# A change to a kernel

A Trainium2 kernel in raw Bass. Each change is traced through the code before it is run; then its result is given, and at the end why.

## The inputs

The reference program's inputs, by name, type and shape:

~~~text
x: float32 [128, 64, 128]
ctx_1024: float32 [128, 64, 128]
mask_1x1xSxS2_if1: int32 [1, 1, 64, 64]
mask_BxS2_if1: int32 [128, 64]
g_xattn: float32 [4]
g_ffn: float32 [4]
L0_xattn_Wq: float32 [128, 128]
L0_xattn_Wk: float32 [128, 128]
L0_xattn_Wv: float32 [128, 128]
L0_xattn_Wp: float32 [128, 128]
L0_xattn_bp: float32 [128]
L0_ffn_ln_gamma: float32 [128]
L0_ffn_ln_beta: float32 [128]
L0_ffn_router_w: float32 [8, 128]
L0_ffn_gate_up_w: float32 [8, 768, 128]
L0_ffn_down_w: float32 [8, 128, 384]
L0_ffn_shared_gate_up_w: float32 [256, 128]
L0_ffn_shared_down_w: float32 [128, 128]
L1_xattn_Wq: float32 [128, 128]
L1_xattn_bq: float32 [128]
L1_xattn_Wk: float32 [128, 128]
L1_xattn_bk: float32 [128]
L1_xattn_Wv: float32 [128, 128]
L1_xattn_bv: float32 [128]
L1_xattn_Wo: float32 [128, 128]
L1_xattn_bo: float32 [128]
L1_ffn_gate_w: float32 [8, 128]
L1_ffn_gate_b: float32 [8]
L1_ffn_rms_w: float32 [8]
L1_ffn_w1: float32 [8, 128, 256]
L1_ffn_b1: float32 [8, 256]
L1_ffn_w2: float32 [8, 256, 128]
L1_ffn_b2: float32 [8, 128]
L2_xattn_w_q: float32 [128, 128]
L2_xattn_w_k: float32 [128, 128]
L2_xattn_w_v: float32 [128, 128]
L2_xattn_w_o: float32 [128, 128]
L2_ffn_weight: float32 [128, 128]
L2_ffn_bias: float32 [128]
L3_xattn_Wq: float32 [16, 128, 8]
L3_xattn_bq: float32 [16, 8]
L3_xattn_Wk: float32 [16, 128, 8]
L3_xattn_bk: float32 [16, 8]
L3_xattn_Wv: float32 [16, 128, 8]
L3_xattn_bv: float32 [16, 8]
L3_xattn_Wo: float32 [128, 128]
L3_xattn_bo: float32 [128]
L3_ffn_router_w: float32 [8, 128]
L3_ffn_w1: float32 [8, 512, 128]
L3_ffn_b1: float32 [8, 512]
L3_ffn_w2: float32 [8, 128, 512]
L3_ffn_b2: float32 [8, 128]
~~~

## The kernel

This version passes the check below. Parts that the changes do not touch are left out, as marked.

~~~python
from contextlib import ExitStack
import numpy as np
import concourse.bass as bass
from concourse import mybir
F32 = mybir.dt.float32
F16 = mybir.dt.float16
BF16 = mybir.dt.bfloat16
F8 = mybir.dt.float8e4
I32 = mybir.dt.int32
ALU = mybir.AluOpType
ACT = mybir.ActivationFunctionType
AX = mybir.AxisListType.X
P = 128
BATCH, SEQ, D = 128, 64, 128
H, DH = 16, 8
TOK = BATCH * SEQ
TILES = TOK // P
LT = 4
CW = LT * P
CHUNKS = TILES // LT
NP = CHUNKS + 1
NK = CHUNKS + 2
NS = TILES + 2
NT = TILES + 1
PAIRS = H // 2
SLOTS = DH + 1
HW = PAIRS * SLOTS
E = 8
EPS = 1e-5
NEG = 1e30
ATTN_SCALE = 1.0 / float(np.sqrt(np.float32(DH)))
GROUPS = {1: [2 * E]}
K0 = 4
N_CONST = 18
N_INIT = 19
RSTEPS = {1: 13}
REXP = {1: (7,)}
QUSES = [5, 3, 3, 3]
ATT = [0, 1, 3, 5]
FFP = {1: 2, 2: 4}
GT = 8
NG = TILES // GT
REGION = TOK + 256
SLOT = 256
NB = 2 * TOK // SLOT + E
XROWS = E * REGION + SLOT
YROWS = NB * SLOT
HB = {0: 3, 3: 4}
WROW = {0: 1152, 3: 1156}
MSTEPS = {0: 29, 3: 30}
WBUF = 3
def program(nc, a, out):
    xg = nc.dram_tensor("xg", (XROWS, D), F32, kind="Internal").ap()
    yg = nc.dram_tensor("yg", (YROWS, D), F32, kind="Internal").ap()
    with ExitStack() as ctx:
        def sb(name, shape, dt=F32):
            return ctx.enter_context(nc.sbuf_tensor(name, shape, dt))
        def psum(name, width):
            return ctx.enter_context(nc.psum_tensor(name, [P, width], F32))
        sems = {}
        def sem(name):
            sems[name] = ctx.enter_context(nc.semaphore(name))
            return sems[name]
# ... lines 64 to 75 left out
        w_ffn = sb("w_ffn", [P, 4096])
        wg = w_ffn[:, 0:WBUF * 1156].rearrange("p (b n) -> p b n", b=WBUF)
        mh = work[:, 0:2048].rearrange("p (b n) -> p b n", b=2)
        msg = work[:, 2048:3584].rearrange("p (b n) -> p b n", b=2)
# ... lines 80 to 118 left out
        gio = sb("gio", [P, 2, 2 * LT, D])
        xin = sb("xin", [P, WBUF, 2, D])
        ysb = sb("ysb", [P, WBUF, 2, D])
        xgT = sb("xgT", [P, 2, SLOT])
        mst = sb("mst", [P, GT, 6])
        mmv = sb("mmv", [P, GT, 2])
        mrstd = sb("mrstd", [P, 2, GT])
        mlg = sb("mlg", [P, 5, GT * E])
        msel = sb("msel", [P, NG, 2, GT, E], BF16)
        mrk = sb("mrk", [P, 2, GT, E])
        mcol = sb("mcol", [P, 10, GT])
        mask16 = sb("mask16", [P, GT, E], BF16)
        macc = sb("macc", [P, 2, 2, E], BF16)
        mpos = sb("mpos", [P, NG, 2, GT])
        posi = sb("posi", [P, NG, 2, GT], I32)
        gts = sb("gts", [P, NG, 2, GT])
        tri = sb("tri", [P, P])
        tri16 = sb("tri16", [P, P], BF16)
        ones16 = sb("ones16", [P, P], BF16)
        tcon = sb("tcon", [P, 32 + NB + E * E])
        tn = sb("tn", [P, 4, E])
        tj = sb("tj", [1, 5, NB])
        table = sb("table", [1, NB, 2], I32)
        padrow = sb("padrow", [1, E], I32)
        ng = sb("ng", [P, 2, LT])
        wq8 = sb("wq8", [P, 2, D], F8)
        wq16 = sb("wq16", [P, D], BF16)
        bias2 = sb("bias2", [P, D])
        psS = psum("psS", 1024)
        psT = psum("psT", 1024)
        psO = psum("psO", 512)
        psY = psum("psY", 512)
        psX = psum("psX", 512)
        psQ = psum("psQ", 512)
        psU = [psS[:, 0:512], psS[:, 512:1024], psT[:, 0:512], psT[:, 512:1024]]
        psG = [psO, psY]
        psB = [(psS, psO), (psT, psQ)]
        const_in, x_in, ctx_in, kexp_in, v2_in = map(sem, ("const_in", "x_in", "ctx_in", "kexp_in", "v2_in"))
        watt_in, wffn_in, mask_in, out_done, x_rest = map(sem, ("watt_in", "wffn_in", "mask_in", "out_done", "x_rest"))
        init, setup, wq_ok, phase_done = map(sem, ("init", "setup", "wq_ok", "phase_done"))
        ln_mv, ln_eps, ln_rstd, ln_xn = map(sem, ("ln_mv", "ln_eps", "ln_rstd", "ln_xn"))
        xt_ps, xt_sb = map(sem, ("xt_ps", "xt_sb"))
        q_ps, q_ev, rope1, rope2, kt_ok, v32_ok, vhi_ok, vlo_ok = map(
            sem, ("q_ps", "q_ev", "rope1", "rope2", "kt_ok", "v32_ok", "vhi_ok", "vlo_ok"))
        s_ps, s_max, s_sub, p_ok, t_ps, phi_ok, plo_ok, pv_ps, rd_ok, att_ok = map(
            sem, ("s_ps", "s_max", "s_sub", "p_ok", "t_ps", "phi_ok", "plo_ok",
                  "pv_ps", "rd_ok", "att_ok"))
        at_ps, at_sb, y_ps, x_up = map(sem, ("at_ps", "at_sb", "y_ps", "x_up"))
        m_ok = sem("m_ok")
        FF = {}
        for n in (1,):
            FF[n] = {k: sem(f"{k}{n}") for k in ("up_ps", "act_ok", "dn_ps", "g_done", "r_ps", "r_seq", "r_act", "r_exp")}
        MO = {}
        for n in (0, 3):
            MO[n] = {k: sem(f"m_{k}{n}") for k in (
                "mv", "ve", "rstd", "xn", "xt_ps", "xt_sb", "r_ps", "seq", "exp", "rank_ps", "sc_done",
                "cnt_ps", "tab", "yrow", "t_ps", "t_sb", "up_ps", "act_ok", "h_ok", "dn_ps", "y_ok", "y_st",
                "g_in", "c_ok")}
            for k in range(WBUF):
                MO[n][f"xl{k}"] = sem(f"m_xl{k}_{n}")
                MO[n][f"wl{k}"] = sem(f"m_wl{k}_{n}")
            for k in range(2):
                MO[n][f"gi{k}"] = sem(f"m_gi{k}_{n}")
        su_ps, su_act, su_h, sd_ps, su_x = map(sem, ("su_ps", "su_act", "su_h", "sd_ps", "su_x"))
        zero_done, pad_done = map(sem, ("zero_done", "pad_done"))
        q8_ok, q16_ok, f_ps, f16_ok, fb_ok, x_f = map(sem, ("q8_ok", "q16_ok", "f_ps", "f16_ok", "fb_ok", "x_f"))
        CREDITED = [plo_ok, s_sub, t_ps, pv_ps, att_ok, at_ps, at_sb, y_ps, x_up, s_ps,
                    f_ps, f16_ok, fb_ok, q16_ok, x_f]
        for n in FF:
            CREDITED += [FF[n][k] for k in ("dn_ps", "g_done", "act_ok", "up_ps")]
        def val(i, u, per, plus):
            return per * u + plus if i is None else i * (2 * per) + (per * u + plus)
        def barrier(e, n):
            e.drain().then_inc(phase_done, 1)
            e.wait_ge(phase_done, 5 * (n + 1))
        def xs(i, u, t, n=1):
            if i is None:
                return x_sb[:, (u * LT + t) * D:(u * LT + t + n) * D]
            return x_sb[:, bass.ds(i * (2 * CW) + (u * LT + t) * D, n * D)]
        def qbase(lay):
            return NP * sum(QUSES[:lay]) + (lay + 1 if lay else 0)
        def ahead(u, s, by):
            return u + (s + by) // LT, (s + by) % LT
        def v3(ap, n):
            return ap.rearrange("p (a b) -> p a b", a=n)
        block = ctx.enter_context(nc.Block())
        @block.sync
        def _(sp):
            nconst = [0]
            def load(dst, src, s=const_in, **kw):
                sp.dma_start(dst, src, **kw).then_inc(s, 16)
                nconst[0] += s is const_in
            x_tiles = x_sb[:, 0:TILES * D].rearrange("p (t d) -> p t d", d=D)
            x_dram = a["x"].rearrange("(t p) d -> p t d", p=P)
            load(x_tiles[:, 0:LT, :], x_dram[:, 0:LT, :], x_in)
            for dst, name in ((ident, "ident"), (cosk, "cosk"), (sink, "sink"), (cosv, "cosv"), (sinv, "sinv"),
                              (vec, "vec"), (b1, "b1")):
                load(dst[:, :], a[name])
            load(rows[:, :, :], a["rows"])
            load(b2[:, :], a["b2"])
            load(rw[:, :, :], a["rw"])
            load(rbc[:, :, :], a["rbc"].broadcast_to([P, 4, E]))
            load(bias2[:, :], a["L2_bias"].broadcast_to([P, D]))
            load(wqs[:, 0, :], a["L2_w"])
            load(tri[:, :], a["tri"])
            load(tcon[:, :], a["tcon"].broadcast_to([P, 32 + NB + E * E]))
            load(tg[:, :], a["gates"].broadcast_to([P, 8]))
            for b in range(2):
                load(m_int[b * SEQ:(b + 1) * SEQ, 0, :], a["mask_qk"])
            assert nconst[0] == N_CONST
            sp.wait_ge(init, N_INIT)
            def attention(lay):
                load(w_att[:, 0:6 if lay == 0 else 4, :], a[f"watt{lay}"], watt_in)
                def load_ffn():
                    load(w_ffn[:, 0:a[f"wffn{lay}"].shape[1]], a[f"wffn{lay}"], wffn_in, max_dma_last_dim=8192)
                def ctx_load(i, u):
# ... lines 235 to 258 left out
                def masks(i, u):
                    at = slice(u * LT, u * LT + LT) if i is None else bass.ds(sp.snap(i * (2 * LT) + u * LT), LT)
                    sp.wait_ge(m_ok, val(i, u, 1, 1))
                    for b in range(2):
                        src = a["mask_bk"][:, b, at, :]
                        sp.dma_start(m_int[b * SEQ:(b + 1) * SEQ, :, :], src.broadcast_to([SEQ, LT, SEQ])).then_inc(mask_in, 16)
                ctx_load(None, 0)
                sp.wait_ge(ctx_in, 16 * (lay * (NP + 1) + 1))
                ctx_load(None, 1)
                if lay == 0:
                    load(x_tiles[:, LT:, :], x_dram[:, LT:, :], x_rest)
                spread_k(None, 0)
                if lay == 2:
                    masks(None, 0)
                    masks(None, 1)
                spread_v(None, 0)
                spread_k(None, 1)
                if lay in (0, 1):
                    load_ffn()
                with sp.Fori(0, CHUNKS // 2) as i:
                    for u in range(2):
                        spread_v(i, u + 1)
                        ctx_load(i, u + 2)
                        if lay == 2:
                            masks(i, u + 2)
                        spread_k(i, u + 2)
                sp.wait_ge(kexp_in, 16 * H * NK * (lay + 1))
                sp.wait_ge(v2_in, 128 * NP * (lay + 1))
                if lay == 2:
                    sp.wait_ge(mask_in, 32 * NK)
                sp.wait_ge(ctx_in, 16 * (NP + 1) * (lay + 1))
            def experts(lay):
                m = MO[lay]
                sp.wait_ge(m["tab"], 1)
                for x in range(E):
                    row = sp.value_load(padrow[0:1, x:x + 1], min_val=0, max_val=E * REGION - SLOT)
                    sp.dma_start(xg[bass.ds(row, SLOT), :].rearrange("(t p) d -> p t d", p=P),
                                 x_sb[:, TILES * D:(TILES + 2) * D].rearrange("p (t d) -> p t d", d=D)).then_inc(pad_done, 16)
                sp.wait_ge(pad_done, 16 * E * (1 + lay // 3))
                sp.wait_ge(m["sc_done"], 16 * 2 * TILES)
                def rows_in(j):
                    b = j % WBUF
                    if j >= WBUF:
                        sp.wait_ge(m["t_ps"], j - WBUF + 1)
                    row = sp.value_load(table[0:1, j, 0:1], min_val=0, max_val=E * REGION)
                    sp.dma_start(xin[:, b, :, :], xg[bass.ds(row, SLOT), :].rearrange("(t p) d -> p t d", p=P))                        .then_inc(m[f"xl{b}"], 16)
                def weights_in(j):
                    b = j % WBUF
                    if j >= WBUF:
                        sp.wait_ge(m["dn_ps"], j - WBUF + 1)
                        if lay == 3:
                            sp.wait_ge(m["y_ok"], j - WBUF + 1)
                    row = sp.value_load(table[0:1, j, 1:2], min_val=0, max_val=(E - 1) * P)
                    sp.dma_start(wg[:, b, 0:WROW[lay]], a[f"wmoe{lay}"][bass.ds(row, P), :]).then_inc(m[f"wl{b}"], 16)
                def block_out(j):
                    sp.wait_ge(m["y_ok"], j + 1)
                    sp.dma_start(yg[j * SLOT:(j + 1) * SLOT, :].rearrange("(t p) d -> p t d", p=P), ysb[:, j % WBUF, :, :])                        .then_inc(m["y_st"], 16)
                for j in range(WBUF):
                    rows_in(j)
                    weights_in(j)
                for j in range(NB):
                    if j + WBUF < NB:
                        rows_in(j + WBUF)
                    block_out(j)
                    if j + WBUF < NB:
                        weights_in(j + WBUF)
                sp.wait_ge(m["y_st"], 16 * NB)
            def store():
                out_t = out.rearrange("(t p) d -> p t d", p=P)
                for u in range(CHUNKS):
                    sp.wait_ge(MO[3]["c_ok"], u + 1)
                    sp.dma_start(out_t[:, u * LT:(u + 1) * LT, :],
                                 x_sb[:, u * CW:(u + 1) * CW].rearrange("p (t d) -> p t d", d=D)).then_inc(out_done, 16)
                sp.wait_ge(out_done, 16 * CHUNKS)
            attention(0)
            barrier(sp, 0)
            barrier(sp, 1)
            experts(0)
            barrier(sp, 2)
            attention(1)
            barrier(sp, 3)
            barrier(sp, 4)
            attention(2)
            barrier(sp, 5)
            barrier(sp, 6)
            attention(3)
            barrier(sp, 7)
            barrier(sp, 8)
            experts(3)
            barrier(sp, 9)
            store()
        @block.gpsimd
        def _(pool):
            e = pool
            for s in CREDITED:
                e.sem_inc(s, K0)
            n_init = [0]
            def fill(ap, v):
                e.memset(ap, v).then_inc(init, 1)
                n_init[0] += 1
            fill(x_sb[:, TILES * D:], 0.0)
            fill(mhalf[:, :], -0.5)
            fill(ones[:, :], 1.0)
            fill(eps[:, :], EPS)
            fill(eps1[:, :], E * float(np.finfo(np.float32).eps))
            fill(ones16[:, :], 1.0)
            fill(macc[:, :, :, :], 0.0)
            for b in range(2):
                fill(kexp[:, b, :, :], 0.0)
                fill(v2[:, b, :, :, :, :], 0.0)
            e.wait_ge(init, 11)
            for b in range(2):
                for par in range(2):
                    for half in range(2):
                        fill(v2[64 * par:64 * par + 64, b, :, 0, 2 * half + par, 64:72], 1.0)
            assert n_init[0] == N_INIT
            def ln(ph, i, u):
                n = val(i, u, 1, ph * NP + 1)
                e.wait_ge(ln_mv, n)
                e.tensor_tensor(ve[:, :], mv[:, :, 1], eps[:, :], ALU.add).then_inc(ln_eps, 1)
                e.wait_ge(ln_eps, n)
                e.tensor_tensor(rstd[:, :], ve[:, :], mhalf[:, :], ALU.pow).then_inc(ln_rstd, 1)
# ... lines 381 to 396 left out
            def gather(lay, u):
                m = MO[lay]
                if u >= 2:
                    e.wait_ge(m["c_ok"], u - 1)
                for c in range(2):
                    for t in range(LT):
                        e.indirect_dma_start(
                            out=gio[:, u % 2, c * LT + t, :], out_offset=None, in_=yg,
                            in_offset=bass.IndirectOffsetOnAxis(
                                ap=posi[:, u // 2, c, (u % 2) * LT + t:(u % 2) * LT + t + 1], axis=0),
                            bounds_check=YROWS - 1).then_inc(m[f"gi{u % 2}"], 16)
            def attention(lay):
                if lay == 0:
                    rope_k(None, 0)
                if lay == 1:
                    gather(0, 0)
                    gather(0, 1)
                ln(ATT[lay], None, 0)
                if lay == 0:
                    rope_v(None, 0)
                v_low(lay, None, 0)
                if lay == 0:
                    rope_k(None, 1)
                if lay == 1:
                    for u in range(CHUNKS):
                        if u + 2 < CHUNKS:
                            gather(0, u + 2)
                        ln(ATT[lay], None, u + 1)
                        v_low(lay, None, u + 1)
                    return
                with e.Fori(0, CHUNKS // 2) as i:
                    for u in range(2):
                        ln(ATT[lay], i, u + 1)
                        if lay == 0:
                            rope_v(i, u + 1)
                        v_low(lay, i, u + 1)
                        if lay == 0:
                            rope_k(i, u + 2)
            def dispatch(lay):
                m = MO[lay]
                if lay == 0:
                    e.wait_ge(zero_done, 16)
                def norm(g):
                    e.wait_ge(m["mv"], g + 1)
                    if g >= 2:
                        e.wait_ge(m["xn"], g - 1)
                    if lay == 0:
                        e.tensor_scalar(mrstd[:, g % 2, :], mmv[:, :, 1], 1.0 + EPS, EPS * EPS, ALU.mult, ALU.add)\
                            .then_inc(m["ve"], 1)
                    else:
                        e.tensor_scalar(mrstd[:, g % 2, :], mmv[:, :, 1], EPS, None, ALU.add).then_inc(m["ve"], 1)
                    e.wait_ge(m["ve"], g + 1)
                    e.tensor_tensor(mrstd[:, g % 2, :], mrstd[:, g % 2, :],
                                    mhalf[:, 0:1].broadcast_to([P, GT]), ALU.pow).then_inc(m["rstd"], 1)
                def scatter(g):
                    e.wait_ge(m["seq"], MSTEPS[lay] * (g + 1))
                    for c in range(2):
                        for t in range(GT):
                            e.indirect_dma_start(
                                out=xg, out_offset=bass.IndirectOffsetOnAxis(ap=posi[:, g, c, t:t + 1], axis=0),
                                in_=gio[:, g % 2, t, :], in_offset=None, bounds_check=XROWS - 1)\
                                .then_inc(m["sc_done"], 16)
                norm(0)
                for g in range(NG):
                    if g + 1 < NG:
                        norm(g + 1)
                    scatter(g)
            def route1(i, u):
                f = FF[1]
                e.wait_ge(f["r_seq"], val(i, u, RSTEPS[1], 3))
                e.tensor_tensor(rs[:, 1, :], rs[:, 0, :], eps1[:, :], ALU.add).then_inc(f["r_act"], 1)
                e.wait_ge(f["r_act"], val(i, u, 2, 1))
                e.tensor_tensor(rs[:, 2, :], rs[:, 1, :], mhalf[:, :], ALU.pow).then_inc(f["r_act"], 1)
            def feed_forward(lay):
                ln(FFP[lay], None, 0)
                if lay == 1:
                    route1(None, 0)
                with e.Fori(0, CHUNKS // 2) as i:
                    for u in range(2):
                        ln(FFP[lay], i, u + 1)
                        if lay == 1:
                            route1(i, u + 1)
            attention(0)
            barrier(e, 0)
            dispatch(0)
            barrier(e, 1)
            barrier(e, 2)
            attention(1)
            barrier(e, 3)
            feed_forward(1)
            barrier(e, 4)
            attention(2)
            barrier(e, 5)
            feed_forward(2)
            barrier(e, 6)
            attention(3)
            barrier(e, 7)
            dispatch(3)
            barrier(e, 8)
            barrier(e, 9)
            for u in range(CHUNKS):
                gather(3, u)
        @block.scalar
        def _(act):
            e = act
            e.wait_ge(init, N_INIT)
            e.wait_ge(const_in, 16 * N_CONST)
            e.dma_start(xg[E * REGION:, :].rearrange("(t p) d -> p t d", p=P),
                        x_sb[:, TILES * D:(TILES + 2) * D].rearrange("p (t d) -> p t d", d=D)).then_inc(zero_done, 16)
            e.activation(tg[:, :], tg[:, :], ACT.Tanh).then_inc(setup, 1)
            def xt(ph, i, u):
                n = val(i, u, 1, ph * NP + 1)
                e.wait_ge(xt_ps, n)
                if i is not None or u >= 2:
                    if ph in ATT:
                        lay = ATT.index(ph)
                        e.wait_ge(q_ps, val(i, u - 1, QUSES[lay], qbase(lay)))
                    else:
                        e.wait_ge(FF[1]["up_ps"], val(i, u - 1, sum(GROUPS[1]), K0))
                e.activation(xT[:, u % 2, :], psX[:, :], ACT.Copy).then_inc(xt_sb, 1)
            def q_use(lay, i, u, j, dst, done=None, **kw):
                e.wait_ge(q_ps, val(i, u, QUSES[lay], qbase(lay) + j + 1))
                ins = e.activation(dst, psQ[:, :], ACT.Identity, **kw)
                ins.then_inc(q_ev, 1)
                return ins
            def k_out(lay, i, u):
                n0 = lay * NK
                if i is not None or u + n0 > 0:
                    e.wait_ge(kexp_in, val(i, u, 16 * H, 16 * H * n0))
                if i is not None or u >= 2:
                    e.wait_ge(s_ps, val(i, u - 1, LT, K0 + lay * NS))
                kw = {} if lay in (0, 2) else {"bias": vec[:, (1 if lay == 1 else 4):(2 if lay == 1 else 5)]}
                q_use(lay, i, u, 0, kT[:, :], **kw)
                if lay == 0:
                    if i is not None or u > 0:
                        e.wait_ge(v32_ok, val(i, u, 1, 0))
                    q_use(lay, i, u, 1, kv_rot[:, :])
            def v_out(lay, i, u):
                n0 = lay * NP
                if i is not None or u + n0 > 0:
                    e.wait_ge(vlo_ok, val(i, u, 1, n0))
                j = 2 if lay == 0 else 1
                q_use(lay, i, u, j, v32[:, :])
                if lay == 0:
                    e.wait_ge(kt_ok, val(i, u, 1, 1))
                    q_use(lay, i, u, j + 1, kv_rot[:, :])
            def v_high(lay, i, u):
                n0 = lay * NP
                if lay == 0:
                    e.wait_ge(v32_ok, val(i, u, 1, 1))
                else:
                    e.wait_ge(q_ev, val(i, u, QUSES[lay], qbase(lay) + 2))
                if i is not None or u + n0 > 0:
                    e.wait_ge(v2_in, val(i, u, 128, 128 * n0))
# ... lines 551 to 561 left out
            def p_high(lay, i, u, s):
                e.wait_ge(t_ps, val(i, u, LT, K0 + lay * NT + s + 1))
                e.wait_ge(pv_ps, val(i, u, LT, K0 + lay * TILES + s - 1))
                e.activation(pT[:, s % 2, 0, :], psT[:, :], ACT.Copy).then_inc(phi_ok, 1)
# ... lines 566 to 570 left out
            def attention(lay):
                k_out(lay, None, 0)
                v_out(lay, None, 0)
                v_high(lay, None, 0)
                xt(ATT[lay], None, 0)
                q_out(lay, None, 0)
                k_out(lay, None, 1)
                exps(lay, None, 0, 0)
                exps(lay, None, 0, 1)
                p_high(lay, None, 0, 0)
                def turn(i, u):
                    for s in range(LT):
                        if s == 1:
                            v_high(lay, i, u + 1)
                        p_high(lay, i, *ahead(u, s, 1))
                        if s == 0 and u > 0:
                            at_out(lay, i, u - 1)
                        exps(lay, i, *ahead(u, s, 2))
                        if s == 0:
                            v_out(lay, i, u + 1)
                            xt(ATT[lay], i, u + 1)
                        if s == 1:
                            q_out(lay, i, u + 1)
                        if s == 3:
                            k_out(lay, i, u + 2)
                turn(None, 0)
                with e.Fori(0, (CHUNKS - 2) // 2) as i:
                    turn(i, 1)
                    turn(i, 2)
                turn(None, CHUNKS - 1)
                at_out(lay, None, CHUNKS - 1)
# ... lines 602 to 605 left out
            def feed_forward(lay):
# ... lines 607 to 610 left out
                def block_act(i, u, hb):
                    n = u * nb + hb
                    e.wait_ge(f["up_ps"], val(i, u, nb, K0 + hb + 1))
                    e.wait_ge(f["dn_ps"], val(i, u, nb, K0 + hb - 3))
                    e.activation(hbuf[:, n % 4, :], psU[n % 4], ACT.Gelu, bias=b1[:, hb:hb + 1]).then_inc(f["act_ok"], 1)
                xt(ph, None, 0)
                route_exp(None, 0)
# ... lines 618 to 625 left out
            def dispatch(lay):
                m = MO[lay]
                def turned(g, c):
                    n = 2 * g + c
                    e.wait_ge(m["xt_ps"], n + 1)
                    if lay == 0:
                        if n >= 2:
                            e.wait_ge(su_ps, n - 1)
                            e.wait_ge(m["r_ps"], g)
                        e.activation(xT[:, c, :], psX[:, :], ACT.Identity, bias=vec[:, 7:8], scale=vec[:, 6:7])\
                            .then_inc(m["xt_sb"], 1)
                    else:
                        if n >= 2:
                            e.wait_ge(m["r_ps"], g)
                        e.activation(xT[:, c, :], psX[:, :], ACT.Copy).then_inc(m["xt_sb"], 1)
                def shared(n):
                    e.wait_ge(su_ps, n + 1)
                    if n >= 2:
                        e.wait_ge(su_h, n - 1)
                    e.activation(sg[:, n % 2, :], psU[2 * (n % 2)], ACT.Silu).then_inc(su_act, 1)
                def expo(g):
                    e.wait_ge(m["seq"], MSTEPS[lay] * g + 2)
                    e.activation(mlg[:, 1, :], mlg[:, 0, :], ACT.Exp).then_inc(m["exp"], 1)
                def expo2(g):
                    e.wait_ge(m["seq"], MSTEPS[lay] * g + 13)
                    e.activation(mcol[:, 6, :], mcol[:, 5, :], ACT.Exp).then_inc(m["exp"], 1)
                for g in range(NG):
                    turned(g, 0)
                    turned(g, 1)
                    if lay == 0:
                        shared(2 * g)
                    expo(g)
                    if lay == 0:
                        shared(2 * g + 1)
                        expo2(g)
            def experts(lay):
                m, n = MO[lay], HB[lay]
                def turned(j):
                    e.wait_ge(m["t_ps"], j + 1)
                    if j >= 2:
                        e.wait_ge(m["up_ps"], (j - 1) if lay == 0 else 2 * (j - 1))
                    if lay == 0:
                        e.activation(xgT[:, j % 2, :], psX[:, 0:SLOT], ACT.Identity, bias=vec[:, 7:8], scale=vec[:, 6:7])\
                            .then_inc(m["t_sb"], 1)
                    else:
                        e.activation(xgT[:, j % 2, :], psX[:, 0:SLOT], ACT.Copy).then_inc(m["t_sb"], 1)
                turned(0)
                for j in range(NB):
                    if j + 1 < NB:
                        turned(j + 1)
                    b = j % 2
                    if lay == 0:
                        e.wait_ge(m["up_ps"], j + 1)
                        if j >= 2:
                            e.wait_ge(m["h_ok"], j - 1)
                        e.activation(msg[:, b, :], psB[b][0][:, 0:n * SLOT], ACT.Silu).then_inc(m["act_ok"], 1)
                    else:
                        e.wait_ge(m["wl%d" % (j % WBUF)], 16 * (j // WBUF + 1))
                        if j >= 2:
                            e.wait_ge(m["dn_ps"], j - 1)
                        for k in range(n):
                            if k % 2 == 0:
                                e.wait_ge(m["up_ps"], 2 * j + k // 2 + 1)
                            act = e.activation(mh[:, b, k * SLOT:(k + 1) * SLOT], psB[b][0][:, k * SLOT:(k + 1) * SLOT],
                                               ACT.Gelu_apprx_tanh, bias=wg[:, j % WBUF, 1024 + k:1025 + k])
                        act.then_inc(m["act_ok"], 1)
            e.wait_ge(setup, 1)
            e.mul(vec[:, 8:9], vec[:, 0:1], ATTN_SCALE).then_inc(setup, 1)
# ... lines 694 to 715 left out
        def _(pe):
# ... lines 717 to 771 left out
            def p_turn(lay, i, u, s):
                e.wait_ge(p_ok, val(i, u, LT, lay * NS + s + 1))
                e.wait_ge(plo_ok, val(i, u, LT, lay * NT + s + K0))
                for r in range(PAIRS):
                    m = e.transpose(psT[:, r * P:(r + 1) * P], sc[:, s % 2, 2 * r:2 * r + 2, :].rearrange("p a b -> p (a b)"), ident[:, :])
                m.then_inc(t_ps, 1)
            def weigh(lay, i, u, s):
                b = u % 2
# ... lines 780 to 805 left out
            def attention(lay):
                e.wait_ge(watt_in, 16 * (lay + 1))
                k_proj(lay, None, 0)
                v_proj(lay, None, 0)
                ln_t(ATT[lay], None, 0)
                q_proj(lay, None, 0)
                k_proj(lay, None, 1)
                scores(lay, None, 0, 0)
                scores(lay, None, 0, 1)
                p_turn(lay, None, 0, 0)
                def turn(i, u):
                    for s in range(LT):
                        scores(lay, i, *ahead(u, s, 2))
                        if s == 1:
                            ln_t(ATT[lay], i, u + 1)
                        p_turn(lay, i, *ahead(u, s, 1))
                        if s == 0 and u > 0:
                            out_turn(lay, i, u - 1)
                        weigh(lay, i, u, s)
                        if s == 0:
                            v_proj(lay, i, u + 1)
                        if s == 1:
                            if u > 0:
                                out_proj(lay, i, u - 1)
                            q_proj(lay, i, u + 1)
                        if s == 3:
                            k_proj(lay, i, u + 2)
                turn(None, 0)
                with e.Fori(0, (CHUNKS - 2) // 2) as i:
                    turn(i, 1)
                    turn(i, 2)
                turn(None, CHUNKS - 1)
                out_turn(lay, None, CHUNKS - 1)
                out_proj(lay, None, CHUNKS - 1)
# ... lines 840 to 848 left out
            def dispatch(lay):
                m = MO[lay]
                def turn_x(g, c):
                    n = 2 * g + c
                    if c == 0:
                        e.wait_ge(m["xn"], g + 1)
                    if n >= 1:
                        e.wait_ge(m["xt_sb"], n)
                    for t in range(LT):
                        mm = e.transpose(psX[:, t * P:(t + 1) * P], gio[:, g % 2, c * LT + t, :], ident[:, :])
                    mm.then_inc(m["xt_ps"], 1)
                def route(g, c):
                    e.wait_ge(m["xt_sb"], 2 * g + c + 1)
                    if c == 0 and g >= 1:
                        e.wait_ge(m["seq"], MSTEPS[lay] * (g - 1) + 2)
                    for t in range(LT):
                        mm = e.matmul(psQ[:, (c * LT + t) * E:(c * LT + t + 1) * E], xT[:, c, t * P:(t + 1) * P],
                                      rw[:, 0 if lay == 0 else 2, :], start=True, stop=True)
                    if c == 1:
                        mm.then_inc(m["r_ps"], 1)
                def shared_up(n):
                    if n >= 2:
                        e.wait_ge(su_h, n - 1)
                    x = xT[:, n % 2, :]
                    e.matmul(psU[2 * (n % 2)], w_ffn[:, 0:P], x, start=True, stop=True)
                    e.matmul(psU[2 * (n % 2) + 1], w_ffn[:, P:2 * P], x, start=True, stop=True).then_inc(su_ps, 1)
                def shared_down(n):
                    e.wait_ge(su_h, n + 1)
                    if n >= 1:
                        e.wait_ge(su_x, n)
                    for t in range(LT):
                        mm = e.matmul(psY[:, t * D:(t + 1) * D], hbuf[:, n % 2, t * P:(t + 1) * P], w_ffn[:, 2 * P:3 * P],
                                      start=True, stop=True)
                    mm.then_inc(sd_ps, 1)
                def rank(g):
                    e.wait_ge(m["seq"], MSTEPS[lay] * g + 18)
                    out8 = psO[:, 0:GT * E].rearrange("p (t x) -> p t x", t=GT)
                    e.matmul(out8, tri16[:, :], mask16[:, :, :], start=True, stop=False)
                    for t in range(GT - 1):
                        e.matmul(out8[:, t + 1:, :], ones16[:, :], mask16[:, t:t + 1, :].broadcast_to([P, GT - 1 - t, E]),
                                 start=False, stop=False, skip_group_check=True)
                    e.matmul(out8, ones16[:, :], macc[:, lay // 3, g % 2, :].rearrange("p (a x) -> p a x", a=1)
                             .broadcast_to([P, GT, E]), start=False, stop=True).then_inc(m["rank_ps"], 1)
                turn_x(0, 0)
                turn_x(0, 1)
                for g in range(NG):
                    route(g, 0)
                    route(g, 1)
                    if lay == 0:
                        shared_up(2 * g)
                        shared_up(2 * g + 1)
                        shared_down(2 * g)
                        shared_down(2 * g + 1)
                    rank(g)
                    if g + 1 < NG:
                        turn_x(g + 1, 0)
                        turn_x(g + 1, 1)
                e.wait_ge(m["seq"], MSTEPS[lay] * NG)
                e.matmul(psO[:, 0:E], ones16[:, :], macc[:, lay // 3, NG % 2, :], start=True, stop=True).then_inc(m["cnt_ps"], 1)
            def experts(lay):
                m, n = MO[lay], HB[lay]
                def turn_x(j):
                    b = j % WBUF
                    e.wait_ge(m[f"xl{b}"], 16 * (j // WBUF + 1))
                    if j >= 1:
                        e.wait_ge(m["t_sb"], j)
                    for t in range(2):
                        mm = e.transpose(psX[:, t * P:(t + 1) * P], xin[:, b, t, :], ident[:, :])
                    mm.then_inc(m["t_ps"], 1)
                def up(j):
                    b, w = j % 2, wg[:, j % WBUF, :]
                    x = xgT[:, b, :]
                    e.wait_ge(m["wl%d" % (j % WBUF)], 16 * (j // WBUF + 1))
                    e.wait_ge(m["t_sb"], j + 1)
                    if lay == 0:
                        if j >= 2:
                            e.wait_ge(m["h_ok"], j - 1)
                        for k in range(3):
                            e.matmul(psB[b][0][:, k * SLOT:(k + 1) * SLOT], w[:, k * P:(k + 1) * P], x, start=True, stop=True)
                        e.matmul(psB[b][0][:, 3 * SLOT:4 * SLOT], w[:, 5 * P:6 * P], x, start=True, stop=True)
                        for k in range(2):
                            mm = e.matmul(psB[b][1][:, k * SLOT:(k + 1) * SLOT], w[:, (3 + k) * P:(4 + k) * P], x,
                                          start=True, stop=True)
                        mm.then_inc(m["up_ps"], 1)
                    else:
                        if j >= 2:
                            e.wait_ge(m["act_ok"], j - 1)
                        for k in range(4):
                            mm = e.matmul(psB[b][0][:, k * SLOT:(k + 1) * SLOT], w[:, k * P:(k + 1) * P], x,
                                          start=True, stop=True)
                            if k % 2 == 1:
                                mm.then_inc(m["up_ps"], 1)
                def down(j):
                    b, w = j % 2, wg[:, j % WBUF, :]
                    e.wait_ge(m["h_ok" if lay == 0 else "act_ok"], j + 1)
                    if j >= 1:
                        e.wait_ge(m["y_ok"], j)
                    d0 = 2 * n * P if lay == 0 else n * P
                    for t in range(2):
                        for k in range(n):
                            mm = e.matmul(psY[:, t * D:(t + 1) * D], mh[:, b, k * SLOT + t * P:k * SLOT + (t + 1) * P],
                                          w[:, d0 + k * D:d0 + (k + 1) * D], start=(k == 0), stop=(k == n - 1),
                                          skip_group_check=True)
                    mm.then_inc(m["dn_ps"], 1)
                turn_x(0)
                for j in range(NB):
                    if j + 1 < NB:
                        turn_x(j + 1)
                    up(j)
                    if j >= 1:
                        down(j - 1)
                down(NB - 1)
            def feed_forward(lay):
                ph = FFP[lay]
# ... lines 963 to 978 left out
                def up(i, u, hb):
                    n = u * nb + hb
                    if hb == 0:
                        e.wait_ge(xt_sb, val(i, u, 1, ph * NP + 1))
                    e.wait_ge(f["act_ok"], val(i, u, nb, K0 + hb - 3))
                    e.matmul(psU[n % 4], w_ffn[:, hb * P:(hb + 1) * P], xT[:, u % 2, :], start=True, stop=True)\
                        .then_inc(f["up_ps"], 1)
                def down(i, u, hb):
                    n = u * nb + hb
                    y = psG[u % 2]
                    if hb == 0:
                        e.wait_ge(f["g_done"], val(i, u, 1, K0 - 1))
                        for t in range(LT):
                            e.matmul(y[:, t * D:(t + 1) * D], ones[:, :], b2[:, :], start=(t == 0), stop=False,
                                     skip_group_check=True)
                    e.wait_ge(f["act_ok"], val(i, u, nb, K0 + hb + 1))
                    for t in range(LT):
                        m = e.matmul(y[:, t * D:(t + 1) * D], hbuf[:, n % 4, t * P:(t + 1) * P],
                                     w_ffn[:, 2048 + hb * D:2048 + (hb + 1) * D],
                                     start=False, stop=(hb == nb - 1), skip_group_check=True)
                    m.then_inc(f["dn_ps"], 1)
                e.wait_ge(wffn_in, 32)
                ln_t(ph, None, 0)
# ... lines 1002 to 1036 left out
        def _(dve):
# ... lines 1038 to 1062 left out
            def ln(ph, i, u):
                ln_stats(i, u)
                ln_apply(ph, i, u)
# ... lines 1066 to 1081 left out
            def over_keys(col):
                return col.rearrange("p (a b) -> p a b", b=1).broadcast_to([P, H, SEQ])
            def shift(lay, i, u, s):
                n = val(i, u, LT, lay * NS + s + 1)
                e.wait_ge(s_ps, val(i, u, LT, K0 + lay * NS + s + 1))
                e.wait_ge(t_ps, val(i, u, LT, K0 + lay * NT + s - 1))
                src = v3(psS[:, :], H)
                e.tensor_reduce(mx[:, :], src, AX, ALU.max).then_inc(s_max, 1)
# ... lines 1090 to 1119 left out
            def combine(lay, u):
                m = MO[lay]
                e.wait_ge(m[f"gi{u % 2}"], 16 * 2 * LT * (u // 2 + 1))
                for c in range(2):
# ... lines 1124 to 1132 left out
            def attention(lay):
                if lay == 2:
                    masks(None, 0)
                if lay == 1:
                    combine(0, 0)
                ln(ATT[lay], None, 0)
                for s in range(2):
                    shift(lay, None, 0, s)
                p_low(lay, None, 0, 0)
                if lay == 0:
                    e.wait_ge(x_rest, 16)
                def turn(i, u):
                    if lay == 2:
                        masks(i, u + 1)
                    if lay == 1 and u + 1 < CHUNKS:
                        combine(0, u + 1)
                    ln_stats(i, u + 1)
                    for s in range(LT):
                        shift(lay, i, *ahead(u, s, 2))
                        if s == 0:
                            ln_apply(ATT[lay], i, u + 1)
                        p_low(lay, i, *ahead(u, s, 1))
                        normalise(lay, i, u, s)
                        if s == 1 and u > 0:
                            x_update(lay, i, u - 1)
                if lay == 1:
                    for u in range(CHUNKS):
                        turn(None, u)
                else:
                    turn(None, 0)
                    with e.Fori(0, (CHUNKS - 2) // 2) as i:
                        turn(i, 1)
                        turn(i, 2)
                    turn(None, CHUNKS - 1)
                x_update(lay, None, CHUNKS - 1)
            def r4(k):
                return rt[:, k, :].rearrange("p (t x) -> p t x", t=LT)
            def over(col):
                return col.rearrange("p (a b) -> p a b", b=1).broadcast_to([P, LT, E])
            def vec8(k):
                return rbc[:, k:k + 1, :].broadcast_to([P, LT, E])
            def logits():
                return psQ[:, 0:LT * E].rearrange("p (t x) -> p t x", t=LT)
            def dispatch(lay):
                m = MO[lay]
                def per8(k):
                    return mlg[:, k, :].rearrange("p (t x) -> p t x", t=GT)
                def col(k):
                    return mcol[:, k, :].rearrange("p (a b) -> p a b", b=1).broadcast_to([P, GT, E])
# ... lines 1182 to 1292 left out
            def block_table(lay):
                m = MO[lay]
                k = [0]
                def step(fn, *args):
                    if k[0] > 0:
                        e.wait_ge(m["cnt_ps"], 1 + k[0])
                    fn(*args).then_inc(m["cnt_ps"], 1)
                    k[0] += 1
                kk = tcon[:, 0:32].rearrange("p (a b) -> p a b", a=1).broadcast_to([P, E, 32])
                jj = tcon[0:1, 32:32 + NB]
                low = tcon[:, 32 + NB:].rearrange("p (a b) -> p a b", a=E)
                cmp32 = ctxT[:, 0, 0:32 * E].rearrange("p (a b) -> p a b", a=E)
                sq = aT[:, 0:E * E].rearrange("p (a b) -> p a b", a=E)
                ge = qT[0:1, :, :].rearrange("p a n -> p (a n)")[:, 0:NB * E].rearrange("p (a b) -> p a b", a=NB)
                gn = ctxT[0:1, :, :].rearrange("p a n -> p (a n)")[:, 0:NB * E].rearrange("p (a b) -> p a b", a=NB)
                e.wait_ge(m["cnt_ps"], 1)
                step(e.tensor_copy, tn[:, 0, :], psO[:, 0:E])
                step(e.tensor_tensor, cmp32, tn[:, 0, :].rearrange("p (a b) -> p a b", b=1).broadcast_to([P, E, 32]),
                     kk, ALU.is_gt)
                step(e.tensor_reduce, tn[:, 1, :], cmp32, AX, ALU.add)
                step(e.tensor_tensor, sq, tn[:, 1:2, :].broadcast_to([P, E, E]), low, ALU.mult)
                step(e.tensor_reduce, tn[:, 2, :], sq, AX, ALU.add)
                step(e.tensor_tensor, ge, tn[0:1, 2:3, :].broadcast_to([1, NB, E]),
                     jj.rearrange("p (a b) -> p a b", b=1).broadcast_to([1, NB, E]), ALU.is_le)
                step(e.tensor_tensor, gn, ge, tn[0:1, 1:2, :].broadcast_to([1, NB, E]), ALU.mult)
                step(e.tensor_reduce, tj[:, 0, :], ge, AX, ALU.add)
                step(e.tensor_reduce, tj[:, 1, :], gn, AX, ALU.add)
                step(e.tensor_tensor, tj[:, 2, :], jj, tj[:, 1, :], ALU.subtract)
                step(e.tensor_scalar, tj[:, 3, :], tj[:, 0, :], float(REGION), None, ALU.mult)
                step(e.scalar_tensor_tensor, tj[:, 4, :], tj[:, 2, :], float(SLOT), tj[:, 3, :], ALU.mult, ALU.add)
                step(e.tensor_scalar, tj[:, 1, :], tj[:, 4, :], float(E * REGION), None, ALU.min)
                step(e.tensor_scalar, tj[:, 2, :], tj[:, 0, :], float(E - 1), float(P), ALU.min, ALU.mult)
                step(e.tensor_copy, table[:, :, 0], tj[:, 1, :])
                step(e.tensor_copy, table[:, :, 1], tj[:, 2, :])
                step(e.tensor_tensor, padrow[:, :], tn[0:1, 0, :], rbc[0:1, 3, :], ALU.add)
                e.wait_ge(m["cnt_ps"], 1 + k[0])
                e.drain().then_inc(m["tab"], 1)
            def result_rows(lay):
                m = MO[lay]
                prod = ctxT[:, :, :].rearrange("p a n -> p (a n)").rearrange("p (n x) -> p n x", x=E)
                off = aT[:, 0:NG * 2 * GT]
                e.tensor_tensor(tn[:, 0, :], tn[:, 2, :], tn[:, 1, :], ALU.subtract).then_inc(m["yrow"], 1)
                e.wait_ge(m["yrow"], 1)
                e.scalar_tensor_tensor(tn[:, 3, :], tn[:, 0, :], float(SLOT), rbc[:, 3, :], ALU.mult, ALU.subtract)                    .then_inc(m["yrow"], 1)
                e.wait_ge(m["yrow"], 2)
                e.tensor_tensor(prod, msel[:, :, :, :, :].rearrange("p g c t x -> p (g c t) x"),
                                tn[:, 3:4, :].broadcast_to([P, NG * 2 * GT, E]), ALU.mult).then_inc(m["yrow"], 1)
                e.wait_ge(m["yrow"], 3)
                e.tensor_reduce(off, prod, AX, ALU.add).then_inc(m["yrow"], 1)
                e.wait_ge(m["yrow"], 4)
                e.wait_ge(m["sc_done"], 16 * 2 * TILES)
                e.tensor_tensor(posi[:, :, :, :].rearrange("p g c t -> p (g c t)"),
                                mpos[:, :, :, :].rearrange("p g c t -> p (g c t)"), off, ALU.add).then_inc(m["yrow"], 1)
            def experts(lay):
                m, n = MO[lay], HB[lay]
                def gate(j):
                    b = j % 2
                    e.wait_ge(m["act_ok"], j + 1)
                    if j >= 2:
                        e.wait_ge(m["dn_ps"], j - 1)
                    e.tensor_tensor(mh[:, b, 2 * SLOT:3 * SLOT], psB[b][0][:, 3 * SLOT:4 * SLOT], msg[:, b, 2 * SLOT:3 * SLOT],
                                    ALU.mult)
                    e.tensor_tensor(mh[:, b, 0:2 * SLOT], psB[b][1][:, :], msg[:, b, 0:2 * SLOT], ALU.mult)\
                        .then_inc(m["h_ok"], 1)
                def result(j):
                    e.wait_ge(m["dn_ps"], j + 1)
                    if j >= WBUF:
                        e.wait_ge(m["y_st"], 16 * (j - WBUF + 1))
                    y = psY[:, 0:2 * D].rearrange("p (t d) -> p t d", t=2)
                    if lay == 0:
                        e.tensor_copy(ysb[:, j % WBUF, :, :], y).then_inc(m["y_ok"], 1)
                    else:
                        e.wait_ge(m["wl%d" % (j % WBUF)], 16 * (j // WBUF + 1))
                        e.tensor_tensor(ysb[:, j % WBUF, :, :], y, wg[:, j % WBUF, 1028:1156].rearrange(
                            "p (a d) -> p a d", a=1).broadcast_to([P, 2, D]), ALU.add).then_inc(m["y_ok"], 1)
                result_rows(lay)
                for j in range(NB):
                    if lay == 0:
                        gate(j)
                    if j >= 1:
                        result(j - 1)
                result(NB - 1)
            def gating(i, u, part):
                f, total = FF[1], RSTEPS[1]
                k = [{0: 0, 1: 3, 2: 7}[part]]
                first = [True]
                def step(fn, *args):
                    if not first[0]:
                        e.wait_ge(f["r_seq"], val(i, u, total, k[0]))
                    first[0] = False
                    fn(*args).then_inc(f["r_seq"], 1)
                    k[0] += 1
                if part == 0:
                    e.wait_ge(f["r_ps"], val(i, u, 1, 1))
                    step(e.tensor_tensor, r4(0), logits(), vec8(0), ALU.add)
                    step(e.tensor_tensor, r4(1), r4(0), r4(0), ALU.mult)
                    step(e.tensor_reduce, rs[:, 0, :], r4(1), AX, ALU.add)
                if part == 1:
                    e.wait_ge(f["r_act"], val(i, u, 2, 2))
                    step(e.tensor_tensor, r4(2), r4(0), over(rs[:, 2, :]), ALU.mult)
                    step(e.tensor_tensor, r4(2), r4(2), vec8(1), ALU.mult)
                    step(e.tensor_reduce, rs[:, 3, :], r4(2), AX, ALU.max)
                    step(e.tensor_tensor, r4(3), r4(2), over(rs[:, 3, :]), ALU.subtract)
                    assert k[0] == REXP[1][0]
                if part == 2:
                    e.wait_ge(f["r_exp"], val(i, u, 1, 1))
                    step(e.tensor_reduce, rs[:, 4, :], r4(4), AX, ALU.add)
                    step(e.reciprocal, rs[:, 5, :], rs[:, 4, :])
                    step(e.tensor_scalar_add, rs[:, 6, :], rs[:, 5, :], 1e-6)
                    step(e.reciprocal, rs[:, 7, :], rs[:, 6, :])
                    step(e.tensor_tensor, rs[:, 7, :], rs[:, 7, :], rs[:, 5, :], ALU.mult)
                    step(e.tensor_scalar, ng[:, u % 2, :], rs[:, 7, :], tg[:, 5:6], None, ALU.mult)
                    assert k[0] == total
            def feed_forward(lay):
                ph = FFP[lay]
                if lay == 2:
                    def quantise(i, u):
                        if i is not None or u >= 2:
                            e.wait_ge(f_ps, val(i, u - 1, 1, K0))
                        e.wait_ge(xt_ps, val(i, u, 1, ph * NP + 1))
                        e.tensor_scalar(kT[:, :], psX[:, :], 240.0, -240.0, ALU.min, ALU.max).then_inc(xt_sb, 1)
                        e.drain()
# ... lines 1415 to 1434 left out
                def combine1(i, u):
                    y = psG[u % 2]
                    e.wait_ge(f["r_seq"], val(i, u, RSTEPS[1], RSTEPS[1]))
                    e.wait_ge(f["dn_ps"], val(i, u, nb, K0 + nb))
                    e.wait_ge(f["g_done"], val(i, u, 1, K0))
                    for t in range(LT):
# ... lines 1441 to 1476 left out
def kernel(**inputs):
    import concourse.bacc as bacc
    from concourse.bass_utils import run_bass_kernel_spmd
    def arr(name):
        return np.asarray(inputs[name])
    def t(name):
        return arr(name).T
# ... lines 1484 to 1490 left out
    def stack(*ms):
        return np.stack(ms, axis=1)
    arrays = {
# ... lines 1494 to 1497 left out
        "cosv": np.tile(cos[:, order], (2, 1)), "sinv": np.tile(sin[:, order], (2, 1)),
# ... lines 1499 to 1504 left out
        "tri": np.triu(np.ones((P, P), f32), 1),
        "tcon": np.concatenate([np.arange(32, dtype=f32) * SLOT, np.arange(NB, dtype=f32),
                                np.tril(np.ones((E, E), f32)).reshape(-1)])[None, :],
        "rw": stack(t("L0_ffn_router_w"), t("L1_ffn_gate_w"), t("L3_ffn_router_w")),
# ... lines 1509 to 1523 left out
    def heads(name):
        return arr(name).transpose(1, 0, 2).reshape(D, D)
# ... lines 1526 to 1542 left out
    for name, v in arrays.items():
        v = np.ascontiguousarray(v)
        feeds[f"in_{name}"] = v
        aps[name] = nc.dram_tensor(f"in_{name}", v.shape, mybir.dt.from_np(v.dtype), kind="ExternalInput").ap()
    out = nc.dram_tensor("out_x", (TOK, D), F32, kind="ExternalOutput").ap()
# ... lines 1548 to 1551 left out
~~~

## The check

Each version is built for the chip and then run in the instruction-level simulator with its race detector on. The run must end, and the outputs must be finite and agree with the reference within bounds. A version can fail by a data race, a semaphore race, a deadlock, NaN or inf, wrong values, a read of memory that it has not written, or a refusal by the build. The simulator fills memory that was never written with NaN and refuses most reads of bytes that still belong to an earlier tile.

## Change 1, to the kernel above

~~~diff
--- before.py
+++ after.py
@@ -310,19 +310,14 @@
                             sp.wait_ge(m["y_ok"], j - WBUF + 1)
                     row = sp.value_load(table[0:1, j, 1:2], min_val=0, max_val=(E - 1) * P)
                     sp.dma_start(wg[:, b, 0:WROW[lay]], a[f"wmoe{lay}"][bass.ds(row, P), :]).then_inc(m[f"wl{b}"], 16)
-                def block_out(j):
-                    sp.wait_ge(m["y_ok"], j + 1)
-                    sp.dma_start(yg[j * SLOT:(j + 1) * SLOT, :].rearrange("(t p) d -> p t d", p=P), ysb[:, j % WBUF, :, :])                        .then_inc(m["y_st"], 16)
                 for j in range(WBUF):
                     rows_in(j)
                     weights_in(j)
                 for j in range(NB):
                     if j + WBUF < NB:
                         rows_in(j + WBUF)
-                    block_out(j)
                     if j + WBUF < NB:
                         weights_in(j + WBUF)
-                sp.wait_ge(m["y_st"], 16 * NB)
             def store():
                 out_t = out.rearrange("(t p) d -> p t d", p=P)
                 for u in range(CHUNKS):
@@ -476,10 +471,18 @@
                         ln(FFP[lay], i, u + 1)
                         if lay == 1:
                             route1(i, u + 1)
+            def results_out(lay):
+                m = MO[lay]
+                for j in range(NB):
+                    e.wait_ge(m["y_ok"], j + 1)
+                    e.dma_start(yg[j * SLOT:(j + 1) * SLOT, :].rearrange("(t p) d -> p t d", p=P), ysb[:, j % WBUF, :, :])\
+                        .then_inc(m["y_st"], 16)
+                e.wait_ge(m["y_st"], 16 * NB)
             attention(0)
             barrier(e, 0)
             dispatch(0)
             barrier(e, 1)
+            results_out(0)
             barrier(e, 2)
             attention(1)
             barrier(e, 3)
@@ -493,6 +496,7 @@
             barrier(e, 7)
             dispatch(3)
             barrier(e, 8)
+            results_out(3)
             barrier(e, 9)
             for u in range(CHUNKS):
                 gather(3, u)
~~~

### Trace

1. The hunks in order.
   - Hunk 1 (sync, `experts`): `block_out` is deleted together with its wait on `y_ok`, its DMA from `ysb[:, j % WBUF]` to `yg` and its `y_st` increment. Its call in the loop and the closing `sp.wait_ge(m["y_st"], 16 * NB)` also go. `rows_in` and `weights_in` stay.
   - Hunk 2 (gpsimd): `results_out(lay)` is added with the same `y_ok` wait, DMA, `y_st` increment and final wait. It is called for layer 0 between barriers 1 and 2.
   - Hunk 3 (gpsimd): `results_out(3)` is called between barriers 8 and 9.

2. Phase placement. Sync runs `barrier(sp, 1)`, `experts(0)`, `barrier(sp, 2)`, and later `barrier(sp, 8)`, `experts(3)`, `barrier(sp, 9)`. Gpsimd now runs `barrier(e, 1)`, `results_out(0)`, `barrier(e, 2)`, and `barrier(e, 8)`, `results_out(3)`, `barrier(e, 9)`. Each engine still adds one to `phase_done` per barrier, so `5 * (n + 1)` is still reached. The new work falls in the phase in which the Vector engine produces `y_ok`.

3. Counts. NB = 2*8192/256 + 8 = 72. `result(j)` adds one to `y_ok` for j = 0..71, since the loop calls `result(j - 1)` and then `result(NB - 1)`. The gpsimd waits run from 1 to 72. `y_st` receives 72 * 16 = 1152, equal to the final wait. Layers 0 and 3 use different semaphores through `MO[lay]`, so nothing is carried over.

4. Could the engines now wait in a ring? `result(j)` for j >= 3 waits `y_st` at 16*(j-2), which needs the store of block j-3, which needs `y_ok` = j-2.
   - j = 3: store 0 needs `y_ok` 1 from `result(0)`, which has no `y_st` wait.
   - j = 40: store 37 needs `y_ok` 38, from `result(37)`.
   - j = 71: store 68 needs `y_ok` 69.
   - Gpsimd waits on nothing else, so the chain always runs backward in j. Sync no longer depends on stores at all; it waits for `t_ps`, `dn_ps` and, in layer 3, `y_ok`. No ring appears.

5. The deleted `sp.wait_ge(m["y_ok"], j + 1)` also held back the loads. Does a load now overtake a reader?
   - `rows_in(j + 3)` writes `xin` slot j % 3 and waits `t_ps` >= j+1. For j = 0, rows 3 wait for `t_ps` 1, which the last transpose of block 0 increments. Those transposes are the only readers of `xin[:, 0]`. For the last trip, rows 71 wait for `t_ps` 69. Closed by `sp.wait_ge(m["t_ps"], j - WBUF + 1)`.
   - `weights_in(j + 3)` in layer 0 waits `dn_ps` >= j+1. The tensor engine reads `wg` slot j % 3 in `up(j)` and `down(j)`, and `dn_ps` is on the last matmul of `down(j)`. Matmuls complete in program order by the Trainium skill's TensorE page, so both reads are over. Scalar and Vector do not read `wg` in layer 0.
   - In layer 3, Scalar reads bias columns `1024 + k`; its last activation increments `act_ok`, which `down(j)` waits for. Vector reads `1028:1156` in `result(j)`, and weights 3 wait for `y_ok` 1 through the retained `if lay == 3` line. Closed for both layers.

6. Semaphores `xl{b}` and `wl{b}`: can an increment for block j+3 meet a wait meant for block j? Load j+3 on `xl` is issued only after `t_ps` j+1, so the tensor engine has passed its `xl` wait for j. For `wl`, `dn_ps` j+1 follows the tensor wait in `up(j)` and, in layer 3, Scalar's wait before `act_ok`. Vector's `wl` wait in layer 3 precedes `y_ok`. Each slot semaphore has at most one load in flight, so the removed wait was not needed here.

7. `ysb` between Vector and the store. `result(j)` writes slot j % 3 and increments `y_ok`; gpsimd waits j+1 and then reads that slot. Block 3 rewrites slot 0 after `y_st` >= 16; block 71 rewrites slot 2 after `y_st` >= 1104, nominally stores 0..68.
   Several stores share `y_st`, however. At block 5 the wait is 48, while stores 2, 3 and 4 may all be in flight. The DMA page of the Trainium skill warns that two in-flight DMAs sharing one semaphore can meet such a wait early.

8. Does the move create or widen that exposure? In the old form `block_out(j-1)` was issued after `y_ok` j, and the sync waits between stores were on `t_ps`, `dn_ps` and `y_ok`, never on `y_st`. Going by the `y_st` waits alone, stores j-3, j-2 and j-1 could be in flight together there too. In the new form the same three can be, all on one issuing queue, with the same increments and the same Vector wait. The structure is equal in those waits, but the queue changes from hardware to software descriptor generation. The same page says that all 16 engines post the +1 under SWDGE; at 128 partitions the hardware form also uses 16. Whether the race detector treats increments of the gpsimd queue as it treated those of the sync queue is not printed. This remains a residual risk, not a finding.

9. Legality of the gpsimd DMA. Source `ysb` is F32 in SBUF with 128 partitions in dim 0; destination `yg` is F32 DRAM, viewed `p t d` as [128, 2, 128]. There is no cast, no transpose and no PSUM. Rows run to 72*256 = 18432 = `YROWS`. The contiguous 512-byte runs give 256 pieces per store, few for the ring. The Vector engine may delay descriptor generation through the shared port, which costs time only.

10. Readers of `yg`. `gather(0, 0)` runs on gpsimd after `barrier(e, 2)`, and `gather(3, u)` after `barrier(e, 9)`. The issuing engine itself now waits `y_st` 1152 first, and a full count means all data landed. Layer 3 stores overwrite `yg` after the layer 1 gathers. Those are waited for in `combine` by `gi{u % 2}` at 64*(2*(u//2)+2), the full count of issued gathers for that slot, on the Vector engine, and several barriers lie between. The literal is `16 * 2 * LT * (u // 2 + 1)`: 128 for u = 0 or 1, and a gather issues 8 DMAs, so 128. The first expression agrees with it. Closed.

11. Sync leaves `experts` without waiting for stores. Its loads for blocks up to 71 are all consumed by the tensor engine before that engine's barrier, so `w_att` and `w_ffn` reloads after barrier 2 are safe. `ysb` is not rewritten before `results_out` ends, because gpsimd's own barrier follows its final wait. `store()` reads `x_sb` under `c_ok` and needs no `y_st`.

12. Scatters on the gpsimd queue from `dispatch` are issued before `results_out` begins. They write `xg`, while the stores touch `ysb` and `yg`. Sync and Vector still wait `sc_done` at 16*2*64 before reading `xg` or rewriting `posi`. There is no overlap.

13. Weighing. No ring, missing order or illegal operand follows from the printed lines. The riskiest new access is the gpsimd DMA read of `ysb`, whose reuse is guarded by `e.wait_ge(m["y_st"], 16 * (j - WBUF + 1))` in `result`; the shared count leaves a modest chance of a semaphore race on the other queue. The forecast is that the version passes.

Verdict before the run: it passes the check (chance of passing: 83 in 100).

### Result

The version failed with a semaphore race.

~~~text
SemaphoreRace: DVE (I-19689) waits for semaphore $172 m_y_st0 >= 16, which can be met by Pool (I-5873) (incremented it to 16) and also by Pool (I-5877) (incremented it to 48): on hardware the wait may pass after either.
~~~

## Trying a fix

Steps 7 and 8 found this. Vector's wait at 16 is `result(3)` needing store 0 on `m_y_st0`; Pool's increment to 48 is store 2, released by `y_ok` 3, unordered after either. Waiting after each store in `results_out` orders all increments, layer 3 included, without new semaphores.

~~~diff
--- before.py
+++ after.py
@@ -478,5 +478,5 @@
                     e.dma_start(yg[j * SLOT:(j + 1) * SLOT, :].rearrange("(t p) d -> p t d", p=P), ysb[:, j % WBUF, :, :])\
                         .then_inc(m["y_st"], 16)
-                e.wait_ge(m["y_st"], 16 * NB)
+                    e.wait_ge(m["y_st"], 16 * (j + 1))
             attention(0)
             barrier(e, 0)
~~~

Store j+1 is issued only after `y_st` reaches 16 * (j + 1), so its increment follows every increment that an earlier Vector wait counts. The last wait is 1152, as before. No ring forms: a store already released by `y_ok` needs nothing more from Vector. No semaphore or space is added. The remaining risk is a second fault hidden behind this one, such as an ordering that sync's old wait on the stores supplied. Chance of passing: 91 in 100.

The patched version passed the check.

The run confirms that this race is gone and that none appears behind it, in either layer; the patched version was not run on a chip. The patch cures the fault but adds more order than the slots need: each store must land before the next is issued, so the overlap of up to three stores is given up. The stores stay on gpsimd, as the change intended. Step 8 saw the exposure but did not count it as a fault.

## Why change 1 failed

The deciding rule is that, where a wait alone has to show that the DMAs it counts are done, an increment which it does not count must be ordered after that wait or after the increments that it counts. Store 2's increment is ordered after neither for the wait at 16. The DMA page's one semaphore per in-flight slot is one way to keep the rule. After the move no such load follows the stores on their queue. A chip could be harmed (not run): 16 can mix several stores' engine completions, and `result(3)` may overwrite `ysb` slot 0 under a lagging engine's read.

The trace in hindsight. Step 8 went wrong. Step 7 had already reached the fault, and step 8 set it aside because "The structure is equal", leaning on the earlier kernel's pass, and called it "a residual risk, not a finding". It compared only the waits on `y_st` and missed the waited `weights_in` loads that followed each store on the sync queue, while noting that the queue's treatment was unknown.

Step 6 had applied a sound test, at most one load in flight per slot semaphore, to `xl` and `wl`; the same test fails for `y_st` in the failing version and holds in the patched version, where one store at a time is in flight.

Step 13's statement that no missing order follows is false for the same reason, and it names that very wait as the guard. Step 4's "Sync no longer depends on stores at all" holds only for direct waits: `dn_ps` follows `y_ok`, and `result` raises `y_ok` only after its `y_st` wait. Its finding of no ring still stands.

Step 11's "`ysb` is not rewritten before `results_out` ends" is false as written: `result(3)` to `result(71)` rewrite its slots while `results_out` runs. The barrier after the final wait holds back only writes of later phases. The counts of 72, 1152, 1104 and 128 recount correctly.

To carry over. When DMAs share a semaphore, or move to another issuing engine, look at every wait on it for an increment that the wait does not count. If such an increment can arrive before the wait passes and is not ordered after the counted ones, the wait does not show that the counted DMAs are done, even when the earlier queue passed the checker.
